# A change to a kernel

A Trainium2 kernel in raw Bass. Each change is traced through the code before it is run; then its result is given, and at the end why.

## The inputs

From the reference program:

~~~python
kernel_name = 'mk_conv_attn_hybrid_d2_conv_nhwc128_8b78d5'
~~~

The reference program's inputs, by name, type and shape:

~~~text
x: float32 [4, 32, 128, 128]
L0_conv_key_w: float32 [1, 16, 16, 9, 2]
L0_conv_key_skip_w: float32 [1, 16]
L0_conv_key_skip_b: float32 [16]
L0_conv_query_w: float32 [1, 16, 16, 9, 2]
L0_conv_query_skip_w: float32 [1, 16]
L0_conv_query_skip_b: float32 [16]
L0_conv_value_w: float32 [1, 16, 16, 9, 2]
L0_conv_value_skip_w: float32 [1, 16]
L0_conv_value_skip_b: float32 [16]
L0_conv_proj_w: float32 [16, 1, 32, 17, 2]
L0_conv_proj_skip_w: float32 [16, 1]
L0_conv_proj_skip_b: float32 [1]
L0_conv_norm1_g: float32 [1]
L0_conv_norm1_b: float32 [1]
L0_conv_attn_norm_g: float32 [1]
L0_conv_attn_norm_b: float32 [1]
L0_conv_norm2_g: float32 [1]
L0_conv_norm2_b: float32 [1]
L0_conv_mixer_w1: float32 [1, 1, 32, 17, 2]
L0_conv_mixer_skip_w1: float32 [1, 1]
L0_conv_mixer_skip_b1: float32 [1]
L0_conv_mixer_norm_g1: float32 [1]
L0_conv_mixer_norm_b1: float32 [1]
L0_conv_mixer_w2: float32 [1, 1, 32, 17, 2]
L0_conv_mixer_skip_w2: float32 [1, 1]
L0_conv_mixer_skip_b2: float32 [1]
L0_conv_mixer_norm_g2: float32 [1]
L0_conv_mixer_norm_b2: float32 [1]
L0_conv_mixer_out_g: float32 [1]
L0_conv_mixer_out_b: float32 [1]
L1_attn_rotation_params: float32 [16384]
L1_attn_entangle_params: float32 [16384]
L1_attn_Wq: float32 [128, 128]
L1_attn_Wk: float32 [128, 128]
L1_attn_Wv: float32 [128, 128]
L1_ffn_router_w: float32 [128, 8]
L1_ffn_router_b: float32 [8]
L1_ffn_expert_w: float32 [8, 128, 128]
L1_ffn_expert_b: float32 [8, 128]
~~~

## The kernel

This version passes the check below. Parts that the changes do not touch are left out, as marked.

~~~python
from contextlib import ExitStack
import numpy as np
import concourse.bass as bass
from concourse import mybir
F32 = mybir.dt.float32
F32R = mybir.dt.float32r
F16 = mybir.dt.float16
ALU = mybir.AluOpType
ACT = mybir.ActivationFunctionType
AX = mybir.AxisListType
P = 128
NB, NT, NH, NW = 4, 32, 128, 128
NI = NB * NT
HEADS = 16
# ... lines 15 to 17 left out
FM = 2 * K17
ROWS = 2 * K17
NM = ROWS * K17
MT = [(m, min(P, NM - m)) for m in range(0, NM, P)]
LOWT = 4
HC = 34
GRP = 4
# ... lines 25 to 29 left out
PIX = NH * NW
# ... lines 31 to 36 left out
EXPERTS = 8
SCALARS = ['L0_conv_norm1_g', 'L0_conv_norm1_b', 'L0_conv_attn_norm_g', 'L0_conv_attn_norm_b',
# ... lines 39 to 42 left out
def tables():
# ... lines 44 to 49 left out
    idft[:K17] = np.cos(2 * np.pi * k * n.T / P)
    idft[K17:FM] = np.sin(2 * np.pi * k * n.T / P)
    twice = np.where(np.arange(P) % K17 > 0, 2.0, 1.0)[:, None]
    batch = np.kron(np.eye(NB), np.ones((NT, NT))) / NT
    low = np.zeros((ROWS, K17))
    low[0:8, 1:9] = 2
# ... lines 56 to 63 stand in the diff
    var[:, 1:, 0, 0] = 0.5
    tie = np.arange(EXPERTS)[None, :] < np.arange(EXPERTS)[:, None]
    axis = np.full(P, P ** -0.5)
    axis[P - 1] -= 1.0
    house = np.eye(P) - 2.0 / (axis @ axis) * np.outer(axis, axis)
    house[:, P - 1] = 0.0
    pick = np.zeros((P, 2))
    pick[P - 1, 0] = 1.0
    def on_all(a):
        return np.broadcast_to(a.reshape(1, -1), (P, a.size))
    three = np.zeros((P, 3, P))
# ... lines 75 to 81 stand in the diff
        where[name] = (at, at + a.shape[1])
        at += a.shape[1]
    return np.concatenate([a for _, a in parts], 1).astype(np.float32), where
class Names(dict):
    def __getattr__(self, name):
        return self[name]
# ... lines 88 to 92 left out
    def step(self, ins):
        ins.then_inc(self.sem, 1)
        self.n += 1
        self.eng.wait_ge(self.sem, self.off + self.n)
    def enter(self, it, per):
        self.before, self.per = self.n, per
# ... lines 99 to 103 left out
def reached(eng, sem, value):
    if not (isinstance(value, int) and value <= 0):
        eng.wait_ge(sem, value)
def over(ap, axis, n):
    shape = list(ap.shape)
    return ap.unsqueeze(axis).to_broadcast(shape[:axis] + [n] + shape[axis:])
def semaphores(nc, held, stage, names):
    made = {n: nc.alloc_semaphore(f"{stage}_{n}") for n in names.split()}
    held.extend(made.values())
    return Names(made)
def memory(nc, ctx, where):
    m = Views()
    def sb(scope, name, shape, dtype=F32):
        return scope.enter_context(nc.sbuf_tensor(name, shape, dtype))
# ... lines 118 to 120 left out
    m.ident = keep[:, 0:P]
    m.tie = keep[:, slice(*where['tie'])].rearrange("p (i j) -> p i j", i=EXPERTS)
    m.house = keep[:, slice(*where['house'])]
    m.pick = keep[:, slice(*where['pick'])]
# ... lines 125 to 128 left out
    m.col = small[:, 144:176]
    m.gram = small[:, 176:208]
    m.pair = [ctx.enter_context(nc.psum_tensor(f"banks_{i}", [P, 1024], F32))[:, :] for i in range(4)]
    m.ps = [m.pair[i // 2][:, i % 2 * 512:i % 2 * 512 + 512] for i in range(8)]
    shared = sb(ctx, "row_stats_and_image_stage", [P, 2 * GRP * NW])
    m.st = shared[:, 0:6 * NI].rearrange("p (t s) -> p t s", s=6)
    with ExitStack() as l0:
# ... lines 136 to 138 left out
        def tab(name, rows=P):
# ... lines 140 to 143 left out
        m.rows, m.cols, m.batch, m.low, m.var = tab('rows', FM), tab('cols', FM), tab('batch'), tab('low'), tab('var')
        pair = sb(l0, "pair", [P, 2, 2 * NM])
        m.wraw = pair[0:64, 0, :].rearrange("p (r k c) -> p r k c", r=ROWS, c=2)
        m.weff = pair[0:64, 1, :].rearrange("p (c m) -> p c m", c=2)
        m.feat = pair[:, 0, :].rearrange("p (x y) -> p x y", x=FM)
# ... lines 149 to 160 left out
        m.modes = sb(l0, "modes", [P, 2, NM])
        r = sb(l0, "transposed", [P, 1920])
        m.turned = r[:, :]
        m.modesT = r[:, 0:1280].rearrange("p (k c t) -> p k c t", k=5, c=2)
        m.wT = r[:, 1280:1920].rearrange("p (k c h) -> p k c h", k=5, c=2)
# ... lines 166 to 180 left out
    m.half33 = b[:, 0:P * FQ].rearrange("p (t x) -> p t x", t=P)
    m.threes = m.coef.rearrange("p x y -> p (x y)")[:, 0:3 * P]
    m.three = m.threes.rearrange("p (j h) -> p j h", j=3)[0:3 * FM]
    m.square = m.a[:, :, :].rearrange("p a b -> p (a b)")[:, 0:FM * FM]
    m.spreadc, m.shift, m.row8 = m.turned[:, 1408:1536], m.turned[:, 1536:1664], m.turned[0:1, 1664:1792]
    m.slots = b[:, 8448:8448 + SLOTS * GRP * NW].rearrange("p (s t w) -> p s t w", s=SLOTS, t=GRP)
# ... lines 187 to 195 stand in the diff
                               for i in range(3))
    m.dcq = b[0:1, 12804:13316].rearrange("p (h s) -> p h s", h=HEADS)
    m.dck = b[0:1, 13316:15364].rearrange("p (h t) -> p h t", h=HEADS)
    m.wk = b[:, 15364:16384]
    m.zprod = [v.rearrange("p (k h t) -> p k h t", k=4, h=4)
# ... lines 201 to 212 left out
        m.wt = sb(l1, "weights", [P, 2, QW])
# ... lines 214 to 235 left out
        m.both = sb(l1, "both_maps", [P, 3 * D])
# ... lines 237 to 251 left out
        m.pb = sb(l2, "scaled", [P, 3, 4, D])
        m.half = sb(l2, "scaled_halves", [P, 2, 2, D])
# ... lines 254 to 266 left out
def stage_tokens(nc, held, m, ins, const):
    s = semaphores(nc, held, "tokens", "dft tables x0 x1 x2 x3 weights cleared scalars v sums averaged added rooted split "
# ... lines 269 to 280 left out
    inside, mean, var, rstd, _ = m.norms
    wide = m.wide
    ready, shift = wide[:, 0:P], wide[:, P:2 * P]
# ... lines 284 to 287 left out
    with nc.Block() as block:
        @block.sync
        def _(sp):
            for g in range(NG):
                if g >= SLOTS:
                    sp.wait_ge(s.first, g - SLOTS + 1)
                sp.dma_start(m.slots[:, g % SLOTS], cols[:, g * GRP:g * GRP + GRP, :]).then_inc(slot[g % SLOTS], 16)
                if g in (3, 6, 9, 12):
                    q = g // 3 - 1
# ... lines 297 to 303 stand in the diff
            pool.tensor_copy(m.rowsH, m.three).then_inc(s.split, 1)
            pool.tensor_copy(m.colsH, m.cols).then_inc(s.split, 1)
            pool.wait_ge(s.split, 2)
            pool.tensor_tensor(m.rowsL, m.three, m.rowsH, ALU.subtract).then_inc(s.split, 1)
            pool.tensor_tensor(m.colsL, m.cols, m.colsH, ALU.subtract).then_inc(s.split, 1)
            pool.wait_ge(s.split, 4)
        @block.scalar
        def _(act):
            def scalar(i):
                src = ins[SCALARS[i]]
                if len(src.shape) == 2:
                    src = src.rearrange("a b -> (a b)")
                act.dma_start(m.sc[:, i:i + 1], src.partition_broadcast(P)).then_inc(s.scalars, 16)
            def conv(i):
# ... lines 318 to 320 left out
                if n == 'proj':
                    w = ins['L0_conv_proj_w'][:, 0]
                    act.dma_start(m.wraw[48:64, 0:16], w[:, 0:16]).then_inc(s.weights, 16)
                    act.dma_start(m.wraw[48:64, K17 + 1:ROWS], w[:, 31:15:-1]).then_inc(s.weights, 16)
# ... lines 325 to 328 left out
                act.dma_start(m.wraw[16 * i:16 * i + 16, 0:8, 0:9], w[:, 0:8]).then_inc(s.weights, 16)
                act.dma_start(m.wraw[16 * i:16 * i + 16, K17 + 1:K17 + 9, 0:9], w[:, 15:7:-1]).then_inc(s.weights, 16)
# ... lines 331 to 334 left out
            act.wait_ge(s.cleared, 1)
            with nc.allow_non_contiguous_dma(reason="skip weights and biases, a few numbers"):
                for g in range(NG):
                    act.wait_ge(s.first, g + 1)
                    act.copy(m.half33[:, g * GRP:g * GRP + GRP, :],
                             m.ps[g % 4][:, 0:GRP * FQ].rearrange("p (t x) -> p t x", t=GRP)).then_inc(s.copied, 1)
# ... lines 341 to 344 left out
                    if g == 28:
                        act.wait_ge(s.added, 1)
                        act.activation(rstd, var, ACT.Sqrt).then_inc(s.rooted, 1)
                    if g == 30:
                        act.wait_ge(s.added, 2)
                        act.activation(m.col[:, 4:5], m.col[:, 3:4], ACT.Sqrt).then_inc(s.rooted, 1)
# ... lines 351 to 359 left out
            act.wait_ge(s.weights, 16 * 8)
            act.wait_ge(s.scalars, 16 * (len(SCALARS) + 7))
        @block.tensor
        def _(pe):
            pe.wait_ge(s.dft, 16)
            for g in range(NG):
# ... lines 366 to 371 left out
                if g == 25:
                    pe.wait_ge(s.tables, 48)
                    pe.wait_ge(s.sums, 1)
                    pe.matmul(m.ps[4][:, 0:32], m.batch, total, start=True, stop=True).then_inc(s.averaged, 1)
                if g == 27:
                    pe.wait_ge(s.sums, 2)
                    pe.matmul(m.ps[5][:, 0:32], m.batch, var, start=True, stop=True).then_inc(s.averaged, 1)
            pe.wait_ge(s.spread, 1)
            pe.matmul(m.ps[6][:, 0:NB], ready, m.ident[:, 0:P:NT], start=True, stop=True)
            pe.matmul(m.ps[6][:, NB:2 * NB], shift, m.ident[:, 0:P:NT], start=True, stop=True).then_inc(s.picked, 1)
# ... lines 382 to 393 left out
        def _(vec):
# ... lines 395 to 412 left out
            vec.tensor_scalar(var, m.ps[5][:, 0:32], EPS, None, ALU.add).then_inc(s.added, 1)
# ... lines 414 to 416 left out
            vec.tensor_copy(shift.rearrange("p (g k) -> p g k", k=4), over(mean, 2, 4)).then_inc(s.spread, 1)
# ... lines 418 to 434 left out
            vec.wait_ge(s.copied, NG)
# ... lines 436 to 455 left out
def load_mixer(eng, m, ins, i, sem):
    w = ins[f'L0_conv_mixer_w{i}'][0, 0]
    eng.dma_start(m.mixw[:, 0:16], w[0:16].partition_broadcast(P)).then_inc(sem, 16)
    eng.dma_start(m.mixw[:, K17 + 1:ROWS], w[31:15:-1].partition_broadcast(P)).then_inc(sem, 16)
def form_modes(vec, c, feat, modes, k):
    f = feat.rearrange("p (a x) (b y) -> p a x b y", a=2, b=2)
    cc, cs, sc, ss = (f[:, a, 0:K17, b, 0:K17] for a in (0, 1) for b in (0, 1))
    re, im = (modes[:, i].rearrange("p (r k) -> p r k", r=ROWS) for i in (0, 1))
    vec.tensor_tensor(re[:, 0:K17], cc, ss, ALU.subtract)
    vec.tensor_tensor(re[:, K17:ROWS], cc, ss, ALU.add)
    vec.tensor_tensor(im[:, K17:ROWS], sc, cs, ALU.subtract)
    c.step(vec.scalar_tensor_tensor(out=im[:, 0:K17], in0=sc, scalar=-1.0, in1=cs, op0=ALU.mult, op1=ALU.subtract))
def stage_modes(nc, held, m):
    s = semaphores(nc, held, "modes", "v modes weights high turned copied gram")
    R2 = 2.0 ** 0.5
    wt = m.weff.rearrange("p c (r k) -> p c r k", r=ROWS)
# ... lines 472 to 479 stand in the diff
    with nc.Block() as block:
        @block.vector
        def _(vec):
            c = Chain(vec, s.v)
            wre, wim = wt[:, 0], wt[:, 1]
            vec.tensor_copy(wre, m.wraw[:, :, :, 0])
            c.step(vec.tensor_copy(wim, m.wraw[:, :, :, 1]))
            pr, nr = wre[0:48, 1:9, 0], wre[0:48, K17 + 1:K17 + 9, 0]
            pi, ni = wim[0:48, 1:9, 0], wim[0:48, K17 + 1:K17 + 9, 0]
            even, odd = m.spare[0:48, 0:8], m.spare[0:48, 8:16]
            vec.tensor_tensor(even, pr, nr, ALU.add)
            c.step(vec.tensor_tensor(odd, pi, ni, ALU.subtract))
            vec.tensor_scalar(pr, even, 0.5, None, ALU.mult)
            vec.tensor_scalar(nr, even, 0.5, None, ALU.mult)
# ... lines 494 to 504 stand in the diff
            c.step(vec.tensor_scalar(h[:, :, 0:K33:32], f[:, :, 0:K33:32], by, R2, ALU.mult, ALU.mult))
            c.step(vec.tensor_scalar(h[:, 0, :], f[:, 0, :], by, R2, ALU.mult, ALU.mult))
            c.step(vec.tensor_scalar(h[:, 0, 0:K33:32], f[:, 0, 0:K33:32], by, None, ALU.mult))
            c.step(vec.memset(h[:, 32:66:33, :], 0.0))
            a1, a2, a3, a4 = (m.spare[:, 16 + 32 * i:48 + 32 * i] for i in range(4))
# ... lines 510 to 535 left out
        def _(pe):
            for i, bank in enumerate(banks):
                if i == 0:
                    pe.wait_ge(s.weights, 1)
                if bank[0][4] == 'modes':
                    pe.wait_ge(s.modes, 1)
# ... lines 542 to 544 left out
                mm.then_inc(s.turned, 1)
            pe.wait_ge(s.high, 1)
            for r, cs in enumerate(hbanks):
# ... lines 548 to 551 left out
                mm.then_inc(s.turned, 1)
            for k in range(HC):
                pe.wait_ge(s.copied, len(banks) + k // 4 + 1)
# ... lines 555 to 557 left out
        def _(act):
            for i, bank in enumerate(banks):
                act.wait_ge(s.turned, i + 1)
                for j, (_, n, dst, wide, _) in enumerate(bank):
                    ins = act.copy(dst, m.ps[i % NBK][0:n, j * P:j * P + wide])
                ins.then_inc(s.copied, 1)
            for r, cs in enumerate(hbanks):
                i = len(banks) + r
                act.wait_ge(s.turned, i + 1)
                act.copy(m.gramT[:, cs[0]:cs[-1] + 1, :].rearrange("p c t -> p (c t)"),
                         m.ps[i % NBK][:, 0:P * len(cs)]).then_inc(s.copied, 1)
def stage_weights(nc, held, m):
    s = semaphores(nc, held, "weights", "v")
    w = weight_views(m)
    with nc.Block() as block:
        @block.scalar
        def _(act):
            for g in range(16, 32):
                act.activation(m.a[:, :, g * 4:g * 4 + 4], m.a[:, :, g * 4:g * 4 + 4], ACT.Identity,
                               bias=m.back[:, g:g + 1], scale=m.rstd[:, g:g + 1])
        @block.vector
        def _(vec):
            c = Chain(vec, s.v)
# ... lines 581 to 599 stand in the diff
            vec.tensor_tensor(w.t3, pi, vi, ALU.mult)
            c.step(vec.tensor_tensor(w.t4, pr, pw, ALU.add))
            vec.tensor_tensor(w.t1, w.t1, w.t2, ALU.add)
            c.step(vec.tensor_tensor(w.t4, w.t4, vi, ALU.mult))
            vec.tensor_tensor(w.ur, w.t1, w.t3, ALU.subtract)
            c.step(vec.tensor_tensor(w.t2, pi, vr, ALU.mult))
# ... lines 606 to 610 left out
            c.step(vec.tensor_tensor(w.cg, sk[:, 0:16], sk[:, 16:32], ALU.mult))
            vec.tensor_scalar(w.cg, w.cg, 64.0, None, ALU.mult)
            c.step(vec.tensor_tensor(w.cm, sk[:, 32:48], sk[:, 48:64], ALU.mult))
            aq, ak = w.sum[0:1, 0, 0:16], w.sum[0:1, 0, 16:32]
            bq, bk = m.biases[0:1, 0:16], m.biases[0:1, 16:32]
            c.step(vec.scalar_tensor_tensor(out=w.r1[0:1], in0=aq, scalar=64.0, in1=bk, op0=ALU.mult, op1=ALU.mult))
# ... lines 617 to 623 stand in the diff
    w = Views()
    w.sum = m.wk[:, 0:240].rearrange("p (k h) -> p k h", k=5)
# ... lines 626 to 653 stand in the diff
            c.step(vec.tensor_tensor(m.score, m.ps[0][:, :].rearrange("p (h s) -> p h s", h=HEADS), m.score, ALU.add))
            c.step(vec.tensor_reduce(w.r1, m.score, AX.X, ALU.max))
            vec.tensor_tensor(m.score, m.score, over(w.r1, 2, NT), ALU.subtract).then_inc(s.sub, 1)
            vec.wait_ge(s.exp, 1)
# ... lines 658 to 729 stand in the diff
def stage_mix(nc, held, m, mix):
    s = semaphores(nc, held, "mix", "v mixed added stored xm odd used scaled summed free reduced turned copied low kept")
    w = weight_views(m)
    NCH = PIX // 512
    LOWS = [(0, 512), (512, 1024), (1024, FM * FM)]
# ... lines 735 to 740 stand in the diff
            for i, (lo, hi) in enumerate(LOWS):
                pe.matmul(m.ps[4 + i][:, 0:hi - lo], m.mixA, f0[:, lo:hi], start=True, stop=True).then_inc(s.low, 1)
            def spatial(n):
                reached(pe, s.added, n - 1)
                if n == 0:
                    pe.wait_ge(s.kept, len(LOWS))
                pe.matmul(m.ps[6 + n % 2], m.mixA, a[:, n * 512:n * 512 + 512], start=True, stop=True).then_inc(s.mixed, 1)
            for i, (k, q) in enumerate(steps):
                m0, n = MT[k]
                if i == 2:
                    pe.wait_ge(s.kept, len(LOWS))
# ... lines 752 to 759 stand in the diff
            for k, (m0, n) in enumerate(MT):
                pe.wait_ge(s.reduced, k + 1)
                if k == 0:
                    pe.wait_ge(s.used, len(steps))
                    pe.wait_ge(s.scaled, len(steps))
                reached(pe, s.copied, k - 2)
                for part in (0, 1):
                    mm = pe.transpose(m.ps[k % 3][:, part * P:part * P + n], m.modesT[0:n, k, part, :], m.ident[0:n, 0:n])
                mm.then_inc(s.turned, 1)
        @block.scalar
        def _(act):
            for i, (lo, hi) in enumerate(LOWS):
                act.wait_ge(s.low, i + 1)
                act.copy(f1[:, lo:hi], m.ps[4 + i][:, 0:hi - lo]).then_inc(s.kept, 1)
            for i, (k, q) in enumerate(steps):
                n = MT[k][1]
# ... lines 776 to 783 stand in the diff
                    act.copy(a[:, j * 512:j * 512 + 512], m.ps[6 + j % 2]).then_inc(s.added, 1)
            for k, (m0, n) in enumerate(MT):
                act.wait_ge(s.turned, k + 1)
                src = m.ps[k % 3][:, 0:2 * P].rearrange("p (c n) -> p c n", c=2)[:, :, 0:n]
                act.copy(m.modes[:, :, m0:m0 + n], src).then_inc(s.copied, 1)
        @block.sync
        def _(sp):
            for q in range(4):
                sp.wait_ge(s.added, NCH // 4 * (q + 1))
                sp.dma_start(mix[:, 32 * q:32 * q + 32, :], m.a[:, 32 * q:32 * q + 32, :]).then_inc(s.stored, 16)
            sp.wait_ge(s.stored, 64)
        @block.vector
        def _(vec):
            def reduce(k):
                n = MT[k][1]
                vec.wait_ge(s.summed, 4 * k + 4)
                for part in (0, 1):
                    e = vec.tensor_reduce(m.modesT[0:n, k, part, :], m.zsum[k % 2][0:n, part], AX.X, ALU.add)
                e.then_inc(s.reduced, 1)
            for i, (k, q) in enumerate(steps):
                n = MT[k][1]
# ... lines 805 to 812 stand in the diff
                if k and q == 1:
                    reduce(k - 1)
            reduce(len(MT) - 1)
            vec.wait_ge(s.reduced, len(MT))
            vec.wait_ge(s.copied, len(MT))
            form_coefficients(vec, m, m.modes[:, 0], m.modes[:, 1])
        @block.gpsimd
        def _(pool):
            for i, (k, q) in enumerate(steps):
                n = MT[k][1]
                pool.wait_ge(s.used, i + 1)
                pool.wait_ge(s.scaled, i + 1)
                if q == 0:
                    reached(pool, s.reduced, k - 1)
                re, im = (m.zsum[k % 2][0:n, part, :, 4 * q:4 * q + 4].rearrange("p t h -> p h t") for part in (0, 1))
                z = m.zprod[i % 4]
                pool.tensor_tensor(re, z[0:n, 0], z[0:n, 1], ALU.subtract)
                pool.tensor_tensor(im, z[0:n, 2], z[0:n, 3], ALU.add).then_inc(s.summed, 1)
def form_coefficients(vec, m, re, im):
    g = m.coef.rearrange("p (a x) (b y) -> p a x b y", a=2, b=2)
    re, im = (v.rearrange("p (r k) -> p r k", r=ROWS) for v in (re, im))
# ... lines 834 to 837 left out
    return vec.scalar_tensor_tensor(out=g[:, 0, :, 1], in0=ip, scalar=-1.0, in1=im_, op0=ALU.mult, op1=ALU.subtract)
# ... lines 839 to 856 left out
def stage_inverse(nc, held, m, kind, mix=None, ins=None):
    s = semaphores(nc, held, "inverse_" + kind, "in0 in1 in2 in3 v sized rooted total scaled turned high low first bhigh "
# ... lines 859 to 870 left out
    def first_mixer(pool):
        scratch = m.ft.rearrange("p x y -> p (x y)")
        zr, zi, t1, t2, wide = (scratch[:, NM * k:NM * k + (NM if k < 4 else 2 * NM)] for k in range(5))
        half = scratch[:, 0:FM * FM].rearrange("p (x y) -> p x y", x=FM)
# ... lines 875 to 880 left out
        pool.memset(m.mixw, 0.0).then_inc(s.cleared, 1)
# ... lines 882 to 888 left out
        re, im = (m.modes[:, i].rearrange("p (r k) -> p r k", r=ROWS) for i in (0, 1))
# ... lines 890 to 894 left out
        pool.wait_ge(s.weights, 32)
# ... lines 896 to 903 left out
        pool.wait_ge(s.turned, len(COEF_BANKS))
# ... lines 905 to 913 left out
    with nc.Block() as block:
        @block.sync
        def _(sp):
            if kind == 'proj':
                mix_img = mix.rearrange("t h w -> h t w")
                for q in range(QUADS):
                    if q >= 4:
                        sp.wait_ge(s.used, 3 * (q - 3))
                    t = slice(12 * q, min(NI, 12 * q + 12))
                    sp.dma_start(m.b[:, t, :], mix_img[:, t, :]).then_inc(arrived[q % 4], 16)
                    if q == 3:
                        sp.wait_ge(s.cleared, 1)
                        load_mixer(sp, m, ins, 1, s.weights)
            if kind == 'mix1':
# ... lines 928 to 934 left out
                sp.wait_ge(s.weights, 32)
        @block.gpsimd
        def _(pool):
            if kind == 'proj':
                first_mixer(pool)
            if kind == 'mix1':
                for b in range(len(sets)):
# ... lines 942 to 946 left out
                    pool.wait_ge(s.ready, b + 1)
# ... lines 948 to 953 left out
        def _(pe):
            def first(q):
# ... lines 956 to 960 left out
                for i, g in enumerate(range(4 * q, min(4 * q + 4, TRIPLES))):
                    n = min(3, NI - 3 * g)
                    part = m.ps[q % 2][0:n * FM, i * NW:i * NW + NW]
# ... lines 964 to 968 left out
            def second(b):
# ... lines 970 to 972 left out
                if b >= 4:
                    pe.wait_ge(s.used, b - 3)
                out = m.ps[2 + b % 4][:, 0:len(gs) * NW]
                part = slice(0, len(gs) * NW)
                pe.matmul(out, m.rowsH[:, j, :], m.halfH[:, q % 2, part], start=True, stop=False)
                pe.matmul(out, m.rowsL[:, j, :], m.halfH[:, q % 2, part], start=False, stop=False)
                pe.matmul(out, m.rowsH[:, j, :], m.halfL[:, q % 2, part], start=False, stop=True).then_inc(s.rows, 1)
            def forward(b):
                pe.wait_ge(s.ready, b + 1)
                if b >= 2:
                    pe.wait_ge(s.copied, b - 1)
# ... lines 984 to 987 left out
            if kind == 'proj':
                pe.wait_ge(s.sized, 1)
                pe.matmul(m.ps[0][:, 0:1], m.unity, m.col[:, 24:25], start=True, stop=True).then_inc(s.total, 1)
            for r, xs in enumerate(COEF_BANKS):
# ... lines 992 to 996 left out
                mm.then_inc(s.turned, 1)
# ... lines 998 to 1010 left out
        def _(act):
            def half(q):
                act.wait_ge(s.first, q + 1)
                if q >= 2:
                    act.wait_ge(s.rows, 3 * (q - 1))
# ... lines 1016 to 1020 left out
            def copied(b):
                act.wait_ge(s.forward, b + 1)
                n = width(b)
                act.copy(images(m.half17, b), m.ps[6 + b % 2][:, 0:n * FM].rearrange("p (t x) -> p t x", t=n))\
                    .then_inc(s.copied, 1)
# ... lines 1026 to 1033 left out
            if kind == 'proj':
                act.wait_ge(s.scaled, 1)
                act.activation(down, m.col[:, 27:28], ACT.Sqrt).then_inc(s.rooted, 1)
                act.wait_ge(s.scaled, 2)
            for r, xs in enumerate(COEF_BANKS):
                act.wait_ge(s.turned, r + 1)
                n = len(xs)
                dst = m.coefH[:, :, xs[0]:xs[0] + n].rearrange("p t x -> p x t")
                src = m.ps[2 + r % 6][0:FM, 0:n * P].rearrange("p (x t) -> p x t", x=n)
# ... lines 1043 to 1068 left out
        def _(vec):
            c = Chain(vec, s.v)
            def half(q):
# ... lines 1072 to 1126 left out
            for r, xs in enumerate(COEF_BANKS):
# ... lines 1128 to 1130 left out
                src = m.ps[2 + r % 6][0:FM, 0:n * P].rearrange("p (x t) -> p x t", x=n)
# ... lines 1132 to 1147 left out
def stage_factors(nc, held, m):
    s = semaphores(nc, held, "factors", "v ones sums summed added rooted row column scale")
    half = m.spare[:, 128:2176]
    ones, total, mean, var = m.spare[:, 0:P], half[:, 0:128], half[:, 128:256], half[:, 256:384]
    root, root2, t = half[:, 384:512], half[:, 512:640], half[:, 640:768]
    dev = half[:, 768:1024].rearrange("p (t k) -> p t k", k=2)
    bi2, prod = half[:, 1024:1152], m.spare[:, 2432:2432 + FM * FM]
# ... lines 1155 to 1229 left out
def stage_mixer(nc, held, m):
    s = semaphores(nc, held, "mixer", "v ones second sums summed added rooted spread rows")
    rounds = [(0, 12), (12, 24), (24, 34)]
    zr, zi, t1, t2 = (m.spare[:, NM * k:NM * k + NM] for k in range(4))
    wide, prod = m.spare[:, 4 * NM:4 * NM + FM * FM], m.spare[:, 0:FM * FM]
    ones = m.unity
    total, mean, t, var = (m.coef.rearrange("p x y -> p (x y)")[:, P * i:P * i + P] for i in range(4))
# ... lines 1237 to 1339 left out
    c.step(vec.scalar_tensor_tensor(out=dev, in0=q, scalar=1.0 / D, in1=dev, op0=ALU.mult, op1=ALU.add))
# ... lines 1341 to 1343 left out
def stage_maps(nc, held, m, ins):
# ... lines 1345 to 1347 left out
    raw, rawT, both, housed, housedT = m.raw, m.rawT, m.both, m.housed, m.housedT
    size, root, fs = m.size, m.root, m.fs
    with nc.Block() as block:
        @block.sync
        def _(sp):
            for i, n in enumerate(names):
                src = ins[n]
                if len(src.shape) == 1:
                    src = src.rearrange("(d e) -> d e", d=D)
# ... lines 1357 to 1387 left out
        def _(vec):
# ... lines 1389 to 1408 left out
            for i in range(3):
                part = housed[:, i * D:i * D + D]
# ... lines 1411 to 1436 left out
QW = 1024
QN = SEQ // QW
# ... lines 1439 to 1469 left out
def stage_attention(nc, held, m):
# ... lines 1471 to 1474 left out
    use = side_uses()
# ... lines 1476 to 1479 left out
        bank, _, freed, n = side(key)
# ... lines 1481 to 1484 left out
        bank, filled, _, n = side(key)
# ... lines 1486 to 1489 left out
    with nc.Block() as block:
        @block.tensor
        def _(pe):
            def scores(t):
# ... lines 1494 to 1502 left out
                part = slice(k * P, k * P + P)
# ... lines 1504 to 1522 left out
            def turn(n, low):
# ... lines 1524 to 1527 left out
                src = m.vL if low else m.vH
# ... lines 1529 to 1546 left out
            def query(c, h):
                pe.wait_ge(s.turned, 4 * c + 4)
                bank = begin(pe, ('query', c, h))
                part = slice(c % QN * QW + 512 * h, c % QN * QW + 512 * h + 512)
# ... lines 1551 to 1554 left out
            def result(c, j):
                pe.wait_ge(s.split, 2 * c + 1 + (j > 0))
                bank = begin(pe, ('result', c, j))
                for i, n in enumerate(tiles(j)):
                    part = slice(n * P, n * P + P)
# ... lines 1560 to 1634 left out
        def _(vec):
            def turned(n, low, i):
# ... lines 1637 to 1666 left out
            def query_low(c, h):
                bank = side(('query', c, h))[0]
                q, part = c % 2, slice(512 * h, 512 * h + 512)
# ... lines 1670 to 1768 left out
        def _(pool):
            done = 0
# ... lines 1771 to 1792 left out
            def split(c, i):
                h, part = i // 2, slice(i // 2 * 512, i // 2 * 512 + 512)
# ... lines 1795 to 1828 left out
BATCHES = [3, 5, 8, 8, 8]
# ... lines 1830 to 1844 left out
def stage_ffn(nc, held, m, ins, out):
# ... lines 1846 to 1860 left out
    with nc.Block() as block:
# ... lines 1862 to 1877 left out
        def _(pe):
# ... lines 1879 to 1884 left out
            def logit(t):
# ... lines 1886 to 1890 left out
                for j in range(GRP):
                    at = ((t - first[k]) * GRP + j) * 2 * EXPERTS
                    part, cols = m.ps[6][:, at:at + 2 * EXPERTS], slice(EXPERTS * D, EXPERTS * D + 2 * EXPERTS)
# ... lines 1894 to 1932 left out
        def _(act):
            def normed(t, tiles):
# ... lines 1935 to 1937 left out
                for j in tiles:
                    img = t * GRP + j
                    e = act.activation(m.ln[:, t % 4, j, 0:D - 1], m.b[:, img, 0:D - 1], ACT.Identity,
                                       scale=m.fac[:, 1, img:img + 1], bias=m.fac[:, 2, img:img + 1])
# ... lines 1942 to 1948 left out
            def exps_of(k):
                act.wait_ge(s.shifted, k + 1)
                part = m.ex[:, 0:BATCHES[k] * GRP, :]
                act.activation(part, part, ACT.Exp).then_inc(s.exp, 1)
            def scaled(n):
# ... lines 1954 to 1957 left out
                for e in range(4):
                    o = act.activation(m.pb[:, n % 3, e, :], m.ps[ABANK[n % 2]][:, e * D:e * D + D], ACT.Copy,
                                       scale=m.gate[:, n, 4 + e:5 + e])
# ... lines 1961 to 2104 left out
def build(nc, ins, const, where, out, upto=99):
    with ExitStack() as ctx:
        mix = nc.dram_tensor("mixed_scratch", (NI, NH, NW), F32, kind="Internal").ap()
        m = memory(nc, ctx, where)
        held = []
# ... lines 2110 to 2136 left out
def kernel(**inputs):
# ... lines 2138 to 2140 left out
    arrays, ins = {}, {}
    for name in NAMES:
        a = np.ascontiguousarray(inputs[name])
        arrays[f"in_{name}"] = a
        ins[name] = nc.dram_tensor(f"in_{name}", a.shape, mybir.dt.from_np(a.dtype), kind="ExternalInput").ap()
# ... lines 2146 to 2152 left out
~~~

## The check

Each version is built for the chip and then run in the instruction-level simulator with its race detector on. The run must end, and the outputs must be finite and agree with the reference within bounds. A version can fail by a data race, a semaphore race, a deadlock, NaN or inf, wrong values, a read of memory that it has not written, or a refusal by the build. The simulator fills memory that was never written with NaN and refuses most reads of bytes that still belong to an earlier tile. The race detector takes semaphore waits and drains, with what follows from them, as order. Queue order serves between TensorE's matmuls and transposes, except in the row-tile case below; on another engine it does not order a compute instruction's write after an earlier compute instruction's read, whatever the distance. It also counts as data races, when nothing orders them, two engines on one PSUM bank and 32-partition quadrant, reads included; two matmuls from different row tiles of one tiling mode into one bank and quadrant; and two Pool instructions in which different Q7 cores both read or both write the same 16 partitions, the cores being counted from each operand's start partition. A wait on an engine's compute instruction covers its earlier compute instructions. Most reads of SBUF or PSUM bytes last written under another tensor's name are refused, padding included.

## Change 1, to the kernel above

~~~diff
--- before.py
+++ after.py
@@ -56,8 +56,11 @@
     low[K17 + 1:K17 + 9, 1:9] = 2
     low[1:9, 0] = 2
     low[0, 0] = 1
-    lowm = np.zeros(P * len(MT))
-    lowm[:NM] = 64 * low.ravel()
+    few = np.zeros((P, 2))
+    for j, (re, im) in enumerate(((1, 0), (0, 1), (1, 0), (0, -1))):
+        for i in range(9):
+            few[9 * j + i] = 64 * low[i, 0] * re, 64 * low[i, 0] * im
+    assert low.sum() == 2 * 136 + 1 and (low[0:8, 1:9] == 2).all() and (low[18:26, 1:9] == 2).all()
     var = np.zeros((2, K17, 2, K17))
     var[:, 1:, :, 1:] = 1
     var[0, 0, :, 1:] = 2
@@ -75,7 +78,7 @@
     for j in range(3):
         three[FM * j:FM * j + FM, j] = idft[:FM]
     parts = [('ident', np.eye(P)), ('tie', on_all(tie)), ('house', house), ('pick', pick), ('dft', dft), ('rows', idft), ('cols', idft * twice),
-             ('batch', batch), ('low', lowm.reshape(len(MT), P).T), ('var', on_all(var)),
+             ('batch', batch), ('low', few), ('var', on_all(var)),
              ('three', three.reshape(P, 3 * P))]
     at, where = 0, {}
     for name, a in parts:
@@ -187,9 +190,19 @@
     m.wide = m.mixw.rearrange("p r k c -> p (r k c)")[:, 0:2 * P]
     m.prod = b[:, 0:8192].rearrange("p (k h t) -> p k h t", k=4, h=HEADS)
     m.hg = b[:, 8448:8448 + FQ * FQ]
-    m.probT = b[:, 8448:10496].rearrange("p (h t) -> p h t", h=HEADS)
-    m.probD = b[:, 0:2048].rearrange("p (h t) -> p h t", h=HEADS)
-    m.mixD = b[:, 2048:2176]
+    m.few = b[:, 8448:10496].rearrange("p (h t) -> p h t", h=HEADS)
+    m.probT = b[:, 8448:9472].rearrange("p (h t) -> p h t", h=HEADS)
+    m.probS = b[:, 9472:9984].rearrange("p (h t) -> p h t", h=HEADS)
+    few = m.feat.rearrange("p x y -> p (x y)")
+    m.fewW = few[0:64, 256:328].rearrange("p (c j i) -> p c j i", c=2, j=4)
+    m.fewX = few[:, 328:400].rearrange("p (s j i) -> p s j i", s=2, j=4)
+    m.wq = few[:, 0:256].rearrange("p (u c h) -> p u c h", u=2, c=2)
+    m.qk = few[:, 400:464].rearrange("p (u h) -> p u h", u=2)
+    m.pq = few[:, 464:592].rearrange("p (i u h) -> p i u h", i=4, u=2)
+    m.aA = few[:, 592:640].rearrange("p (i h) -> p i h", i=3)
+    m.aS = few[:, 640:656]
+    m.lowW = b[0:64, 0:256].rearrange("p (c m) -> p c m", c=2)
+    m.lowX = b[:, 256:512].rearrange("p (c m) -> p c m", c=2)
     m.mixT = b[:, 2176:2304]
     m.mixA = m.turned[:, 1280:1408]
     m.score, m.expo, m.prob = (b[:, 10496 + 512 * i:11008 + 512 * i].rearrange("p (h s) -> p h s", h=HEADS)
@@ -297,7 +310,7 @@
                     sp.dma_start(m.a[:, q * Q:q * Q + Q, :], x[:, q * Q:q * Q + Q, :]).then_inc(arrived[q], 16)
         @block.gpsimd
         def _(pool):
-            pool.memset(m.wraw, 0.0).then_inc(s.cleared, 1)
+            pool.memset(m.feat, 0.0).then_inc(s.cleared, 1)
             pool.memset(m.turned, 0.0)
             pool.memset(m.unity, 1.0)
             pool.wait_ge(s.tables, 48)
@@ -472,8 +485,10 @@
     jobs = []
     for k, (m0, n) in enumerate(MT):
         jobs += [(m.weff[:, cpt, m0:m0 + n], n, m.wT[0:n, k, cpt, :], 64, 'weights') for cpt in (0, 1)]
-    for k, (m0, n) in enumerate(MT):
-        jobs += [(m.modes[:, cpt, m0:m0 + n], n, m.modesT[0:n, k, cpt, :], P, 'modes') for cpt in (0, 1)]
+    jobs += [(m.lowW[:, cpt], P, m.wq[:, 0, cpt, :], 64, 'weights') for cpt in (0, 1)]
+    jobs += [(m.fewW[:, cpt].rearrange("p j i -> p (j i)"), 36, m.wq[0:36, 1, cpt, :], 64, 'weights') for cpt in (0, 1)]
+    jobs += [(m.lowX[:, cpt], P, m.modesT[:, 0, cpt, :], P, 'modes') for cpt in (0, 1)]
+    jobs += [(m.fewX[:, cpt].rearrange("p j i -> p (j i)"), 36, m.modesT[0:36, 1, cpt, :], P, 'modes') for cpt in (0, 1)]
     banks = [jobs[i:i + 2] for i in range(0, len(jobs), 2)]
     hbanks = [list(range(i, min(HC, i + 4))) for i in range(0, HC, 4)]
     NBK = 6
@@ -494,11 +509,27 @@
             vec.tensor_scalar(pi, odd, 0.5, None, ALU.mult)
             vec.tensor_scalar(ni, odd, -0.5, None, ALU.mult)
             c.step(vec.memset(wim[0:48, 0:1, 0], 0.0))
+            for cpt, half in ((0, wre), (1, wim)):
+                vec.tensor_copy(m.fewW[:, cpt], over(half[:, 0:9, 0], 1, 4))
+                pick = m.lowW[:, cpt].rearrange("p (a r k) -> p a r k", a=2, r=8)
+                vec.tensor_copy(pick[:, 0], half[:, 0:8, 1:9])
+                vec.tensor_copy(pick[:, 1], half[:, 18:26, 1:9])
             vec.drain().then_inc(s.weights, 1)
             form_modes(vec, c, m.ft, m.modes, K33)
             flat = m.modes.rearrange("p c m -> p (c m)")
             c.step(vec.tensor_scalar(flat, flat, m.col[:, 0:1], None, ALU.mult))
             c.step(vec.tensor_tensor(m.modes[:, 0, 0:1], m.modes[:, 0, 0:1], m.col[:, 1:2], ALU.add))
+            x0, x1 = (m.modes[:, part].rearrange("p (r k) -> p r k", r=ROWS)[:, 0:9, 0] for part in (0, 1))
+            for part in (0, 1):
+                v = m.modes[:, part].rearrange("p (r k) -> p r k", r=ROWS)
+                pick = m.lowX[:, part].rearrange("p (a r k) -> p a r k", a=2, r=8)
+                vec.tensor_copy(pick[:, 0], v[:, 0:8, 1:9])
+                vec.tensor_copy(pick[:, 1], v[:, 18:26, 1:9])
+            vec.tensor_copy(m.fewX[:, 0, 0], x0)
+            vec.tensor_copy(m.fewX[:, 0, 1:3], over(x1, 1, 2))
+            vec.tensor_copy(m.fewX[:, 0, 3], x0)
+            vec.tensor_copy(m.fewX[:, 1, 0:2], over(x0, 1, 2))
+            vec.tensor_copy(m.fewX[:, 1, 2:4], over(x1, 1, 2))
             vec.drain().then_inc(s.modes, 1)
             h, f, by = m.hg.rearrange("p (x y) -> p x y", x=FQ), m.ft, m.col[:, 0:1]
             c.step(vec.tensor_scalar(m.hg, m.ft.rearrange("p x y -> p (x y)"), by, 2.0, ALU.mult, ALU.mult))
@@ -581,19 +612,23 @@
             sk = m.skips
             n5 = len(MT)
             c.step(vec.tensor_tensor(w.sum, m.wT[:, :, 0, 0:48], over(sk[:, 0:48], 1, n5), ALU.add))
-            qr, kr, vr = w.sum[:, :, 0:16], w.sum[:, :, 16:32], w.sum[:, :, 32:48]
-            qi, ki, vi, pi = (m.wT[:, :, 1, 16 * i:16 * i + 16] for i in range(4))
+            vr = w.sum[:, :, 32:48]
+            vi, pi = (m.wT[:, :, 1, 16 * i:16 * i + 16] for i in (2, 3))
             v0, pr = m.wT[:, :, 0, 32:48], m.wT[:, :, 0, 48:64]
-            low = over(m.low, 2, HEADS)
-            vec.tensor_tensor(w.t1, qr, kr, ALU.mult)
-            vec.tensor_tensor(w.t2, qi, ki, ALU.mult)
-            vec.tensor_tensor(w.t3, qi, kr, ALU.mult)
-            c.step(vec.tensor_tensor(w.t4, qr, ki, ALU.mult))
-            vec.tensor_tensor(w.t1, w.t1, w.t2, ALU.add)
-            c.step(vec.tensor_tensor(w.t3, w.t3, w.t4, ALU.subtract))
-            vec.tensor_tensor(w.ar, w.t1, low, ALU.mult)
-            c.step(vec.tensor_tensor(w.ai, w.t3, low, ALU.mult))
-            c.step(vec.tensor_scalar(w.an, w.ai, -1.0, None, ALU.mult))
+            c.step(vec.tensor_tensor(m.qk, m.wq[:, :, 0, 0:32], over(sk[:, 0:32], 1, 2), ALU.add))
+            q0, k0, q1, k1 = m.qk[:, :, 0:16], m.qk[:, :, 16:32], m.wq[:, :, 1, 0:16], m.wq[:, :, 1, 16:32]
+            vec.tensor_tensor(m.pq[:, 0], q0, k0, ALU.mult)
+            vec.tensor_tensor(m.pq[:, 1], q1, k1, ALU.mult)
+            vec.tensor_tensor(m.pq[:, 2], q1, k0, ALU.mult)
+            c.step(vec.tensor_tensor(m.pq[:, 3], q0, k1, ALU.mult))
+            vec.tensor_tensor(m.pq[:, 0], m.pq[:, 0], m.pq[:, 1], ALU.add)
+            c.step(vec.tensor_tensor(m.pq[:, 2], m.pq[:, 2], m.pq[:, 3], ALU.subtract))
+            vec.tensor_scalar(m.aA[:, 0, :], m.pq[:, 0, 0], 128.0, None, ALU.mult)
+            vec.tensor_scalar(m.aA[:, 1, :], m.pq[:, 2, 0], 128.0, None, ALU.mult)
+            vec.tensor_scalar(m.aA[:, 2, :], m.pq[:, 2, 0], -128.0, None, ALU.mult)
+            c.step(vec.tensor_scalar(m.aS, m.pq[:, 0, 1], m.low[:, 0:1], None, ALU.mult))
+            c.step(vec.scalar_tensor_tensor(out=m.aS, in0=m.pq[:, 2, 1], scalar=m.low[:, 1:2], in1=m.aS,
+                                            op0=ALU.mult, op1=ALU.add))
             pw = over(sk[:, 48:64], 1, n5)
             vec.tensor_tensor(w.t1, v0, pw, ALU.mult)
             vec.tensor_tensor(w.t2, pr, vr, ALU.mult)
@@ -617,7 +652,7 @@
             c.step(vec.scalar_tensor_tensor(out=w.r2[0:1], in0=ak, scalar=64.0, in1=bq, op0=ALU.mult, op1=ALU.mult))
             c.step(vec.scalar_tensor_tensor(out=w.r3[0:1], in0=bq, scalar=64.0, in1=bk, op0=ALU.mult, op1=ALU.mult))
             vec.tensor_copy(m.dcq, over(w.r1[0:1], 2, NT))
-            c.step(vec.tensor_tensor(m.dck, over(m.modesT[0:1, 0, 0, :], 1, HEADS), over(w.r2[0:1], 2, P), ALU.mult))
+            c.step(vec.tensor_tensor(m.dck, over(m.modesT[0:1, 1, 1, :], 1, HEADS), over(w.r2[0:1], 2, P), ALU.mult))
             c.step(vec.tensor_tensor(m.dck, m.dck, over(w.r3[0:1], 2, P), ALU.add))
             c.step(vec.memset(w.one[0:1], 1.0))
 def weight_views(m):
@@ -626,28 +661,24 @@
     big = [m.wk[:, 240 + 80 * i:320 + 80 * i].rearrange("p (k h) -> p k h", k=5) for i in range(9)]
     w.ar, w.ai, w.an, w.ur, w.ui, w.t1, w.t2, w.t3, w.t4 = big
     w.cg, w.cm = m.wk[:, 960:976], m.wk[:, 976:992]
-    w.r1, w.mix = m.wk[:, 640:656], m.wk[:, 656:688]
+    w.r1, w.mix, w.mixT = m.wk[:, 640:656], m.wk[:, 656:688], m.wk[:, 688:720]
     w.r2, w.r3, w.one = m.wk[:, 720:736], m.wk[:, 800:816], m.wk[:, 880:912]
     return w
 def stage_scores(nc, held, m):
-    s = semaphores(nc, held, "scores", "v a p0 p1 p2 p3 used done sub exp cleared probs turned copied mixed mixc")
+    s = semaphores(nc, held, "scores", "v p0 p1 p2 p3 p4 done sub exp cleared mixed mixc")
     w = weight_views(m)
-    ready = [s.p0, s.p1, s.p2, s.p3]
-    left = [(w.ar, 0), (w.ai, 1), (w.ar, 1), (w.an, 0)]
+    ready = [s.p0, s.p1, s.p2, s.p3, s.p4]
+    left = [(0, 0), (1, 1), (0, 1), (2, 0)]
     with nc.Block() as block:
-        def operands(k, j):
-            a, part = left[j]
-            return over(m.modesT[:, k, part, :], 1, HEADS), over(a[:, k, :], 2, P)
+        def operands(j):
+            i, part = left[j]
+            return over(m.modesT[:, 0, part, :], 1, HEADS), over(m.aA[:, i, :], 2, P)
         @block.vector
         def _(vec):
             c = Chain(vec, s.v)
-            for k in range(LOWT):
-                for j in (0, 1):
-                    if k:
-                        vec.wait_ge(s.used, 4 * (k - 1) + j + 1)
-                    x, a = operands(k, j)
-                    vec.tensor_tensor(m.prod[:, j], x, a, ALU.mult).then_inc(ready[j], 1)
-            sh = [HEADS, NT]
+            for j in (0, 1):
+                x, a = operands(j)
+                vec.tensor_tensor(m.prod[:, j], x, a, ALU.mult).then_inc(ready[j], 1)
             gram = over(m.gram, 1, HEADS)
             c.step(vec.tensor_tensor(m.score, gram, over(w.cg, 2, NT), ALU.mult))
             vec.wait_ge(s.done, 1)
@@ -658,72 +689,56 @@
             c.step(vec.tensor_reduce(w.r1, m.expo, AX.X, ALU.add))
             c.step(vec.reciprocal(w.r1, w.r1))
             c.step(vec.tensor_tensor(m.prob, m.expo, over(w.r1, 2, NT), ALU.mult))
+            c.step(vec.transpose(m.probS.rearrange("p h t -> p (h t)"), m.prob.rearrange("p h s -> p (h s)")))
             vec.wait_ge(s.cleared, 2)
             for b in range(NB):
                 q = slice(NT * b, NT * b + NT)
-                ins = vec.tensor_copy(m.probD[q, :, NT * b:NT * b + NT], m.prob[q])
-            ins.then_inc(s.probs, 1)
+                vec.tensor_copy(m.probT[q, :, NT * (b % 2):NT * (b % 2) + NT], m.probS[q])
             c.step(vec.tensor_tensor(m.score, m.prob, over(w.cm, 2, NT), ALU.mult))
             c.step(vec.tensor_reduce(w.mix, m.score.rearrange("p h s -> p s h"), AX.X, ALU.add))
+            c.step(vec.transpose(w.mixT, w.mix))
             for b in range(NB):
                 q = slice(NT * b, NT * b + NT)
-                ins = vec.tensor_copy(m.mixD[q, NT * b:NT * b + NT], w.mix[q])
-            ins.then_inc(s.probs, 1)
-            vec.wait_ge(s.mixed, 1)
-            c.step(vec.tensor_copy(m.mixT, m.ps[5][:, 0:P]))
-            vec.scalar_tensor_tensor(out=m.mixA, in0=m.ps[5][:, 0:P], scalar=m.col[:, 0:1], in1=m.ident,
+                ins = vec.tensor_copy(m.mixT[q, NT * b:NT * b + NT], w.mixT[q])
+            c.step(ins)
+            vec.scalar_tensor_tensor(out=m.mixA, in0=m.mixT, scalar=m.col[:, 0:1], in1=m.ident,
                                      op0=ALU.mult, op1=ALU.add)
             vec.tensor_scalar(m.row8, m.unity[0:1, :], m.col[0:1, 8:9], None, ALU.mult)
             vec.tensor_scalar(m.spreadc, m.unity, m.col[:, 1:2], None, ALU.mult).then_inc(s.mixc, 1)
-            vec.wait_ge(s.mixed, 2)
+            vec.wait_ge(s.mixed, 1)
             c.step(vec.tensor_copy(m.shift, m.ps[6][:, 0:P]))
         @block.gpsimd
         def _(pool):
-            for k in range(LOWT):
-                if k:
-                    pool.wait_ge(s.used, 4 * (k - 1) + 3)
-                x, a = operands(k, 2)
-                pool.tensor_tensor(m.prod[:, 2], x, a, ALU.mult).then_inc(ready[2], 1)
+            x, a = operands(2)
+            pool.tensor_tensor(m.prod[:, 2], x, a, ALU.mult).then_inc(ready[2], 1)
+            pool.tensor_tensor(m.few[0:36], over(m.modesT[0:36, 1, 0, :], 1, HEADS), over(m.aS[0:36], 2, P), ALU.mult)\
+                .then_inc(ready[4], 1)
             pool.wait_ge(s.done, 1)
-            pool.memset(m.probD, 0.0).then_inc(s.cleared, 1)
-            pool.memset(m.mixD, 0.0).then_inc(s.cleared, 1)
+            pool.memset(m.probT, 0.0).then_inc(s.cleared, 1)
+            pool.memset(m.mixT, 0.0).then_inc(s.cleared, 1)
         @block.scalar
         def _(act):
-            for k in range(LOWT):
-                if k:
-                    act.wait_ge(s.used, 4 * (k - 1) + 4)
-                a, part = left[3]
-                for h in range(HEADS):
-                    ins = act.activation(m.prod[:, 3, h, :], m.modesT[:, k, part, :], ACT.Copy, scale=a[:, k, h:h + 1])
-                ins.then_inc(ready[3], 1)
+            for h in range(HEADS):
+                ins = act.activation(m.prod[:, 3, h, :], m.modesT[:, 0, 0, :], ACT.Copy, scale=m.aA[:, 2, h:h + 1])
+            ins.then_inc(ready[3], 1)
+            act.activation(m.col[:, 14:15], m.col[:, 0:1], ACT.Exp)
             act.wait_ge(s.sub, 1)
             act.activation(m.expo, m.score, ACT.Exp).then_inc(s.exp, 1)
-            for i in range(4):
-                act.wait_ge(s.turned, i + 1)
-                act.copy(m.probT[:, 4 * i:4 * i + 4, :].rearrange("p h t -> p (h t)"), m.ps[1 + i][:, :])\
-                    .then_inc(s.copied, 1)
         @block.tensor
         def _(pe):
-            for k in range(LOWT):
-                for j in range(4):
-                    pe.wait_ge(ready[j], k + 1)
-                    for b in range(NB):
-                        q = slice(NT * b, NT * b + NT)
-                        mm = pe.matmul(m.ps[0][q, :], m.modesT[:, k, j // 2, q], m.prod[:, j, :, q],
-                                       start=(k == 0 and j == 0), stop=False)
-                    mm.then_inc(s.used, 1)
+            for i, j in enumerate((0, 2, 3, 1, 4)):
+                pe.wait_ge(ready[j], 1)
+                for b in range(NB):
+                    q = slice(NT * b, NT * b + NT)
+                    if j == 4:
+                        pe.matmul(m.ps[0][q, :], m.modesT[0:36, 1, 1, q], m.few[0:36, :, q], start=False, stop=False)
+                    else:
+                        pe.matmul(m.ps[0][q, :], m.modesT[:, 0, j // 2, q], m.prod[:, j, :, q], start=(i == 0), stop=False)
             for b in range(NB):
                 q = slice(NT * b, NT * b + NT)
-                pe.matmul(m.ps[0][q, :], m.modesT[0:1, 0, 0, q], m.dcq, start=False, stop=False)
+                pe.matmul(m.ps[0][q, :], m.modesT[0:1, 1, 1, q], m.dcq, start=False, stop=False)
                 mm = pe.matmul(m.ps[0][q, :], w.one[0:1], m.dck[:, :, q], start=False, stop=True)
             mm.then_inc(s.done, 1)
-            pe.wait_ge(s.probs, 1)
-            for h in range(HEADS):
-                mm = pe.transpose(m.ps[1 + h // 4][:, (h % 4) * P:(h % 4) * P + P], m.probD[:, h, :], m.ident)
-                if h % 4 == 3:
-                    mm.then_inc(s.turned, 1)
-            pe.wait_ge(s.probs, 2)
-            pe.transpose(m.ps[5][:, 0:P], m.mixD, m.ident).then_inc(s.mixed, 1)
             pe.wait_ge(s.mixc, 1)
             pe.matmul(m.ps[6][:, 0:P], m.spreadc, m.mixT, start=True, stop=False)
             pe.matmul(m.ps[6][:, 0:P], m.unity[0:1, :], m.row8, start=False, stop=True).then_inc(s.mixed, 1)
@@ -735,6 +750,9 @@
     f0, f1 = (v.rearrange("p x y -> p (x y)") for v in (m.feat0, m.feat))
     steps = [(k, q) for k in range(len(MT)) for q in range(4)]
     a = m.a[:, :, :].rearrange("p a b -> p (a b)")
+    def spectral(i, part, h=None):
+        v = m.pair[i % 3].rearrange("p (a c h t) -> p h a c t", a=2, c=2, h=4)[:, :, :, part, :]
+        return v if h is None else v[:, h]
     with nc.Block() as block:
         @block.tensor
         def _(pe):
@@ -752,8 +770,10 @@
                 reached(pe, s.used, i - 2)
                 reached(pe, s.scaled, i - 2)
                 for part in (0, 1):
-                    mm = pe.matmul(m.ps[2 * (i % 3) + part][0:n, :], m.modes[:, part, m0:m0 + n],
-                                   m.probT[:, 4 * q:4 * q + 4, :], start=True, stop=True)
+                    for half in (0, 1):
+                        rows = slice(64 * half, 64 * half + 64)
+                        mm = pe.matmul(m.ps[2 * (i % 3) + half][0:n, 256 * part:256 * part + 256], m.modes[rows, part, m0:m0 + n],
+                                       m.probT[rows, 4 * q:4 * q + 4, :], start=True, stop=True)
                 mm.then_inc(s.xm, 1)
                 for j in range(2 * i, min(2 * i + 2, NCH)):
                     spatial(j)
@@ -776,8 +796,8 @@
                 act.wait_ge(s.odd, i + 1)
                 reached(act, s.summed, i - 3)
                 for h in range(4):
-                    o = act.activation(m.zprod[i % 4][0:n, 3, h, :], m.ps[2 * (i % 3) + 1][0:n, h * P:h * P + P], ACT.Copy,
-                                       scale=w.ur[0:n, k, 4 * q + h:4 * q + h + 1])
+                    o = act.activation(m.zprod[i % 4][0:n, 3, h, :].rearrange("p (a t) -> p a t", a=2), spectral(i, 1, h)[0:n],
+                                       ACT.Copy, scale=w.ur[0:n, k, 4 * q + h:4 * q + h + 1])
                 o.then_inc(s.scaled, 1)
                 for j in range(2 * i, min(2 * i + 2, NCH)):
                     act.wait_ge(s.mixed, j + 1)
@@ -805,8 +825,9 @@
                 vec.wait_ge(s.xm, i + 1)
                 reached(vec, s.summed, i - 3)
                 for j, part, u in ((1, 1, w.ui), (0, 0, w.ur), (2, 0, w.ui)):
-                    src = m.ps[2 * (i % 3) + part][0:n, :].rearrange("p (h t) -> p h t", h=4)
-                    ins = vec.tensor_tensor(m.zprod[i % 4][0:n, j], src, over(u[0:n, k, 4 * q:4 * q + 4], 2, P), ALU.mult)
+                    z = m.zprod[i % 4][0:n, j].rearrange("p h (a t) -> p h a t", a=2)
+                    by = over(over(u[0:n, k, 4 * q:4 * q + 4], 2, 2), 3, 64)
+                    ins = vec.tensor_tensor(z, spectral(i, part)[0:n], by, ALU.mult)
                     if j == 1:
                         ins.then_inc(s.odd, 1)
                 ins.then_inc(s.used, 1)
~~~

### Trace

1. The hunks in order.
- `tables`: `low` shrinks from [128,5] to `few` [128,2], read through `m.low`.
- `memory`: new views `few` (b 8448:10496), `probT` (8448:9472), `probS` (9472:9984), `lowW` (b 0:256), `lowX` (b 256:512); `wq`, `fewW`, `fewX`, `qk`, `pq`, `aA`, `aS` in `feat` columns 0:656.
- `stage_tokens`: the Pool memset covers `m.feat` instead of `m.wraw`.
- `stage_modes`: the job list changes, and vector copies are added before two drains.
- `stage_weights`: new products in `pq`, `aA`, `aS`; `dck` reads `modesT[0:1, 1, 1]`; `w.mixT` is wk 688:720.
- `stage_scores`: one k round, `p4` added, `used/probs/turned/copied` removed, DVE transposes replace PE transposes, one early Exp.
- `stage_mix`: matmuls split into rows 0:64 and 64:128, banks `2*(i%3)+half`; readers go through `spectral` on `m.pair[i % 3]`.

2. `stage_tokens`. `m.feat` is `pair[:, 0, :]` and contains `wraw`. `cleared` still gets one increment. `NM = ROWS*K17 = 578`, so `2*NM = 1156 = 34*34`, which fits. All 128 rows of `wq` now start at zero, so `wq[36:128, 1]` is written data.

3. `stage_modes`, vector side. Does writing `fewW` (feat 256:328, rows 0:64) overtake the reads of `wraw`? `c.step(vec.tensor_copy(wim, m.wraw[:, :, :, 1]))` waits on that copy and covers the earlier one. The new copies read `wre/wim` after `c.step(vec.memset(wim...))`. `lowX` and `fewX` read `modes` after `c.step(... m.col[:, 1:2], ALU.add)`, and `vec.drain().then_inc(s.modes, 1)` publishes them. ScalarE writes `wq` after `turned`, which follows `weights`, which follows the `wraw` reads. `lowW/lowX` reuse b 0:512, read earlier as `half33` in a previous stage.

4. Jobs: 10 + 2 + 2 weights, 2 + 2 modes, giving 18 jobs and 9 banks of one kind each, so `bank[0][4] == 'modes'` first holds at i = 7. The gram wait uses `len(banks) + k // 4 + 1` and follows the count. The bank-reuse waits are in left-out lines 542 to 551. `wq[0:64]` aliases old `wraw` bytes: slot u = 0 is written on 128 rows, slot u = 1 on rows 0:36. Rows 36:64 keep finite raw weights.

5. `stage_weights`. `qk` to `pq`: stepped. `pq[:,0] += pq[:,1]` follows the step on `pq[:,3]`. `aA` and `aS` read `pq` after the step on `pq[:, 2]`, and the second `aS` write follows a step. The removed block ended in a step before `w.t1` is rewritten, and the new block ends in one too. `few` is zero on rows 36 and up, so `aS` there is zero times a finite value. `modesT[0:1, 1, 1]` is `fewX[:, 1, 0, 0]`, that is x0 at mode (0,0), as before.

6. Score values. The old sum is re·(ar·re + ai·im) + im·(ar·im − ai·re). For the nine column-0 modes, the moving side `fewX[0]` is x0, x1, x1, x0, the stationary side `fewX[1]` is x0, x0, x1, x1, and the factors are ar, ai, ar, −ai. These are the same four terms. The 128 other modes have weight 64·2 = 128. The assert gives 128·2 + 8·2 + 1 = 273, which holds.

7. `stage_scores` order. Pool writes `prod[:, 2]` (`p2`), then `few[0:36]` (`p4`), at disjoint bytes. Is there a cross-core race? Every Pool operand starts at partition 0, so each core keeps its partitions. PE waits on all five `ready` semaphores. The first matmul per quadrant has `start=(i == 0)`. `probT` and `probS` overlay `few`. Pool clears `probT` after `pool.wait_ge(s.done, 1)`, and the vector transpose into `probS` comes after `vec.wait_ge(s.done, 1)`. `done` follows PE's wait on `p4` and its reads of `few`. The copies into `probT` and `mixT` follow `vec.wait_ge(s.cleared, 2)`. The 36-row matmul targets the same bank as the 128-row and 1-row ones. All of them start at partition 0, so they do not come from different row tiles of one mode.

8. The early Exp writes `m.col[:, 14:15]` and reads `col[:, 0:1]`. No printed line of this stage touches column 14. Whether a later stage reads it is left out. `mixc` follows `c.step(ins)` on `mixT`, and `mixed` now has one increment, which matches `wait_ge(s.mixed, 1)`. The DVE transpose works in 32×32 blocks, which suits [128,512] and [128,32]. `w.mixT` overlays `t2`, which is dead by then.

9. `stage_mix`, PE. Row tile 0 writes the even bank and row tile 64 writes the odd bank, so the two row tiles never share a bank within a step. Both parts in one bank use start and stop at disjoint columns, with no accumulation. Output column t is 64·a + t, which matches the block layout of `probT`.

10. `stage_mix`, readers. Before the change, part 1 was bank 2r+1 and part 0 was bank 2r (r = i % 3). Vector read part 1 first with `if j == 1: ins.then_inc(s.odd, 1)`, then read only bank 2r. ScalarE waited with `act.wait_ge(s.odd, i + 1)` and read only bank 2r+1. Does that separation survive? `pair[r]` is now split as `(a c h t)` with a = 2, c = 2, h = 4, t = 64:
- a = 0 is columns 0:512, bank 2r; a = 1 is columns 512:1024, bank 2r+1.
- `spectral(i, 1, h)` reads columns 256+64h onward in both banks.
- `spectral(i, 0)` reads columns 0:256 in both banks.

11. Trip i = 0, n = 128. Vector waits for `xm >= 1`, issues j = 1 (`odd` = 1), then j = 0 and j = 2, both reading banks 0 and 1 on all four quadrants. ScalarE's printed waits are `odd >= 1` and `reached(act, s.summed, -3)`, which is skipped. Its four activations read banks 0 and 1 on the same quadrants. `odd` covers only j = 1, and `used` fires after j = 2, but no printed ScalarE line waits on it. Vector does not wait on `scaled` between j = 1 and j = 0. The two streams therefore overlap. Trip i = 10 repeats this on banks 2 and 3 after `summed >= 7`, which orders only older steps. Trip i = 19 (n = 66) repeats it on banks 2 and 3, quadrants 0 to 2. The Trainium skill, "PSUM — Partial Sum Buffer", states that ScalarE and VectorE reads of one bank and quadrant collide even at disjoint columns. The check counts this as a data race.

12. Remaining places. PE's reuse of a pair is gated by `used` and `scaled` at i − 2, which covers step i − 3 on both banks. The vector operand `spectral` has three free dims with one PSUM input. `zprod` writes stay disjoint by j.

13. Weighing. Steps 2 to 9 close on printed lines, and the values agree algebraically. The unordered ScalarE and VectorE reads of one PSUM bank pair in `stage_mix` exist on every schedule, from i = 0. No earlier fault shows in the printed code. The forecast is a PSUM bank conflict reported as a data race.

Verdict before the run: it fails with a data race (chance of passing: 6 in 100).

### Result

The version failed with a data race.

~~~text
PsumBankConflict: PSUM bank conflict (core 0): Activation READ(banks_0) and the earlier DVE READ(banks_0) both use PSUM bank 0, partitions 0-31, and nothing orders them: the earlier instruction is DVE instruction #303 and engine Activation is only synchronized with DVE instructions through #301.
Prior Instruction I-1697 : DVE TensorTensor out=[dt.float32@images_b_set+1024:[[16384, 128], [1, 512]]] in=[dt.float32@banks_0_set:[[1024, 128], [64, 4], [512, 2], [1, 64]], dt.float32@images_b_set+15924:[[16384, 128], [1, 4], [0, 2], [0, 64]]] op=AluOpType.mult  update:S[mix_used]++1
Current Instruction I-1492 : ACT Activation wait:S[mix_odd]>=1 out=[dt.float32@images_b_set+1536:[[16384, 128], [1, 128]]] in=[dt.float32@banks_0_set+256:[[1024, 128], [512, 2], [1, 64]], 0, dt.float32@images_b_set+15844:[[16384, 128], [1, 1]], 0] func=ActivationFunctionType.Copy 
~~~

## Trying a fix

Step 11 found it: at i = 0 I-1492 is ScalarE's first activation, released by `mix_odd`, which covers DVE through #301 (j = 1); I-1697 (#303) is j = 2, signalling `mix_used`. ScalarE must wait for `used`, since `spectral` makes both engines need both banks.

~~~diff
--- before.py
+++ after.py
@@ -794,5 +794,5 @@
             for i, (k, q) in enumerate(steps):
                 n = MT[k][1]
-                act.wait_ge(s.odd, i + 1)
+                act.wait_ge(s.used, i + 1)
                 reached(act, s.summed, i - 3)
                 for h in range(4):
~~~

`used` is raised by j = 2, and a wait on it covers j = 1 and j = 0, so ScalarE reads a pair only after VectorE. The next reuse already waits for `scaled` through PE. VectorE's step i needs only older `summed` counts, so no waiting cycle appears; `odd` stays as an unread count. The remaining risk is a later fault that this one hid, such as a left-out reader of column 14. Chance of passing: 85 in 100.

The patched version passed the check.

The run confirms that waiting on `used` clears the race; the patched version was not run on a chip. This cures the fault: both engines need both banks, so ScalarE gives up its overlap with j = 0 and j = 2. The forecast's "needs only older `summed` counts" is too narrow: `vec.wait_ge(s.xm, i + 1)` also applies. Before PE's step i it waits for `used` and `scaled` of step i − 3 at the latest, so no cycle appears there. The increment of `s.odd` is now dead and could be removed. No left-out reader of column 14 caused a failure.

## Why change 1 failed

The deciding rule comes from the message and agrees with the Trainium skill, "PSUM — Partial Sum Buffer": ScalarE and VectorE collide on one bank and quadrant, reads and disjoint columns included. Before the change ScalarE read the odd bank while the later vector reads stayed in the even one. A chip would be harmed too where the reads overlap: that page reports an error status and wrong data (not run).

The trace in hindsight. Steps 10 and 11 decided it and hold.

Step 8 is false in "`w.mixT` overlays `t2`". `w.mixT` is wk 688:720, inside `t1` (240 + 80·5 = 640 to 720); `t2` is 720:800.

Step 3's `half33` reuse, step 4's bank-reuse waits and step 8's column 14 rested on unseen code. Step 13 is therefore false in "Steps 2 to 9 close on printed lines". The patched version keeps that code and passed, so the simulator accepts it. The trace named no second fault, and the run showed none.

To carry over. When a change rearranges matmul outputs across PSUM banks, map each ScalarE and VectorE access to its banks and quadrants again. A wait that covered only one vector read is enough only while the later vector reads stay in other banks or other quadrants, or are ordered against ScalarE's reads in some other way.
